# Two DMA transposes of the sums in flight, with their semaphore split by parity, and a new schedule for the ScalarE scan for full words

A Trainium2 kernel in raw Bass, reviewed for correctness before it was run.

## The reference

~~~python
import numpy as np
import jax
import jax.numpy as jnp
def _softmax(x, axis=-1):
    return jax.nn.softmax(x, axis=axis)
def _gelu(x):
    return jax.nn.gelu(x, approximate=True)
def _silu(x):
    return jax.nn.silu(x)
def _sigmoid(x):
    return jax.nn.sigmoid(x)
def _layernorm(x, axis=-1, eps=1e-05):
    m = jnp.mean(x, axis=axis, keepdims=True)
    v = jnp.var(x, axis=axis, keepdims=True)
    return (x - m) / jnp.sqrt(v + eps)
def _scatter_add(tgt, idx, src, axis=0):
    return tgt.at[idx].add(src)
def _segment_sum(src, seg, n):
    return jax.ops.segment_sum(src, seg, n)
kernel_name = 'mk_gnn_preln_d1_gnn_r8_5a9f36'
def setup_inputs(seed: int=0):
    np.random.seed(seed)
    _w = jnp.asarray
    def _rec_inputs():
        import jax
        import jax.numpy as jnp
        _gk = jax.random.key(seed)
        x = -0.000202 + 1 * jax.random.normal(jax.random.fold_in(_gk, 1), (6250, 64), jnp.float32)
        src = jax.random.randint(jax.random.fold_in(_gk, 2), (200000,), 0, 6250, jnp.int32)
        dst = jax.random.randint(jax.random.fold_in(_gk, 3), (200000,), 0, 6250, jnp.int32)
        _o = jnp.argsort(dst, stable=True)
        src = src[_o]
        dst = dst[_o]
        return (x, src, dst)
    x, src, dst = _rec_inputs()
    def _L0_gnn_setup():
        import jax, jax.numpy as jnp
        import numpy as np
        N_NODES = 12500
        N_EDGES = 200000
        D = 64
        def _ngcf_conv(x, W1, W2, src, dst, n_nodes):
            ones = jnp.ones(src.shape[0], dtype=x.dtype)
            deg_out = jnp.clip(jax.ops.segment_sum(ones, src, num_segments=n_nodes), 1.0)
            deg_in = jnp.clip(jax.ops.segment_sum(ones, dst, num_segments=n_nodes), 1.0)
            norm = jax.lax.rsqrt(deg_out[src] * deg_in[dst])
            h_src = x[src]
            h_dst = x[dst]
            msg = (h_src @ W1 + h_src * h_dst @ W2) * norm[:, None]
            agg = jax.ops.segment_sum(msg, dst, num_segments=n_nodes)
            return x @ W1 + agg
        key = jax.random.key(seed)
        ks = jax.random.split(key, 8)
        s = 1.0 / np.sqrt(D)
        return {'x': jax.random.normal(ks[0], (N_NODES, D), dtype=jnp.float32), 'edge_src': jax.random.randint(ks[1], (N_EDGES,), 0, N_NODES, dtype=jnp.int32), 'edge_dst': jax.random.randint(ks[2], (N_EDGES,), 0, N_NODES, dtype=jnp.int32), 'W1_1': jax.random.normal(ks[3], (D, D), dtype=jnp.float32) * s, 'W2_1': jax.random.normal(ks[4], (D, D), dtype=jnp.float32) * s, 'W1_2': jax.random.normal(ks[5], (D, D), dtype=jnp.float32) * s, 'W2_2': jax.random.normal(ks[6], (D, D), dtype=jnp.float32) * s}
    _L0_gnn_all = _L0_gnn_setup()
    _L0_gnn_in = {k: v for k, v in _L0_gnn_all.items() if k in ('W1_1', 'W2_1', 'W1_2', 'W2_2')}
    del _L0_gnn_all
    return {'x': x, 'src': src, 'dst': dst, 'L0_gnn_W1_1': _L0_gnn_in['W1_1'], 'L0_gnn_W2_1': _L0_gnn_in['W2_1'], 'L0_gnn_W1_2': _L0_gnn_in['W1_2'], 'L0_gnn_W2_2': _L0_gnn_in['W2_2']}
def reference(x, src, dst, L0_gnn_W1_1, L0_gnn_W2_1, L0_gnn_W1_2, L0_gnn_W2_2):
    import jax
    import jax.numpy as jnp
    def _L0_gnn_ref(x, edge_src, edge_dst, W1_1, W2_1, W1_2, W2_2):
        import jax, jax.numpy as jnp
        import numpy as np
        N_NODES = 12500
        N_EDGES = 200000
        D = 64
        def _ngcf_conv(x, W1, W2, src, dst, n_nodes):
            ones = jnp.ones(src.shape[0], dtype=x.dtype)
            deg_out = jnp.clip(jax.ops.segment_sum(ones, src, num_segments=n_nodes), 1.0)
            deg_in = jnp.clip(jax.ops.segment_sum(ones, dst, num_segments=n_nodes), 1.0)
            norm = jax.lax.rsqrt(deg_out[src] * deg_in[dst])
            h_src = x[src]
            h_dst = x[dst]
            msg = (h_src @ W1 + h_src * h_dst @ W2) * norm[:, None]
            agg = jax.ops.segment_sum(msg, dst, num_segments=n_nodes)
            return x @ W1 + agg
        n = x.shape[0]
        h = _ngcf_conv(x, W1_1, W2_1, edge_src, edge_dst, n)
        h = jax.nn.relu(h)
        h = _ngcf_conv(h, W1_2, W2_2, edge_src, edge_dst, n)
        return h
    h = jnp.maximum(_layernorm(x, axis=-1), 0.0)
    x = x + _L0_gnn_ref(h, src, dst, L0_gnn_W1_1, L0_gnn_W2_1, L0_gnn_W1_2, L0_gnn_W2_2)
    return x
_drawn_inputs = setup_inputs
def setup_inputs(seed=0):
    import zlib
    import numpy as np
    out = dict(_drawn_inputs(seed))
    spreads = {}
    factors = {}
    for name, (base, spread) in spreads.items():
        noise = np.random.default_rng([zlib.crc32(name.encode()), seed]).standard_normal(out[name].shape)
        drawn = base * np.exp(spread * noise) if base else spread * noise
        out[name] = jnp.asarray(drawn.astype(out[name].dtype))
    for name, factor in factors.items():
        out[name] = (out[name] * factor).astype(out[name].dtype)
    return out
~~~

## The kernel before

This version passed the check below.

Parts that the change does not touch are left out, as marked.

~~~python
from contextlib import ExitStack
import concourse.bass as bass
from concourse import mybir
from concourse.alu_op_type import AluOpType as ALU
FP32 = mybir.dt.float32
BF16 = mybir.dt.bfloat16
FP16 = mybir.dt.float16
FP8 = mybir.dt.float8e4
FP8E5 = mybir.dt.float8e5
I32 = mybir.dt.int32
U32 = mybir.dt.uint32
I16 = mybir.dt.int16
U16 = mybir.dt.uint16
ACT = mybir.ActivationFunctionType
AX = mybir.AxisListType
NODES, D, EDGES = 6250, 64, 200000
P, Q = 125, 50
BLOCKS = 49
WORDS = 16
PERWORD = 8
GROUPS = BLOCKS * WORDS
TILES, ROWS = 7, 112
PER_TILE = BLOCKS // TILES
SPAN = 320
WIDE = 384
STEPS = WIDE // 128
BSTEPS = WORDS * STEPS
LSTEPS = WORDS * 5 // 2
ULOWS = LSTEPS // 2
GRAIN = 16
ROWLEN = 1600
SROWS = EDGES // ROWLEN
SAMPLES = ROWLEN // GRAIN
WINDOW = SAMPLES + 1
LASTBEGIN = (EDGES - SPAN) // GRAIN
LOS_RING = 3
HOT_RING = 4
TURN_RING = 3
SLOTS = 18
FULL = 65535.0
EARLY_TILES = 4
EPS = 1e-5
UNIT = 2.0 ** -9
EDGE_UNIT = 2.0 ** -13
BOTH = 1.0 + 0x3C / 1024.0
# ... lines 46 to 48 left out
HPITCH = 56
PIECE = 7
HALF = 8 * (Q - 1)
COLS = HALF + Q - 1
UNITS = 2 * BLOCKS
USTEPS = BSTEPS // 2
UPT = 2 * PER_TILE
KEYLEN = BLOCKS * LSTEPS * 2
STACKLEN = 2 * PER_TILE * WIDE
MID = 24
LNQ = 10
EARLY = 26
LATE = 43
class Kit:
    pass
class Chain:
    def __init__(self, eng, sem):
        self.eng, self.sem, self.n = eng, sem, 0
    def __call__(self, ins):
        self.n += 1
        ins.then_inc(self.sem, 1)
        self.eng.wait_ge(self.sem, self.n)
def wait_alone(eng, sem, value, tally):
    eng.wait_ge(sem, value)
    eng.sem_inc(tally, 1)
def node_rows(dram, s, b0, b1):
    rows = 32
# ... lines 76 to 78 left out
def gnn(nc, x, src, dst, w1_1, w2_1, w1_2, w2_2, out):
    weights = (w1_1, w2_1, w1_2, w2_2)
    with ExitStack() as ctx:
        flag = ctx.enter_context(nc.sbuf_tensor("flag", [1, 1], I32))
# ... lines 83 to 88 left out
def fast_path(nc, c, x, src, dst, weights, out, flag):
    def sb(name, shape, dt):
        return c.enter_context(nc.sbuf_tensor(name, shape, dt))
    def ps(name, shape, dt=FP32):
        return c.enter_context(nc.psum_tensor(name, shape, dt))
    def sem(name):
        return c.enter_context(nc.semaphore(name))
    ptab = nc.dram_tensor("p_table", [PER_TILE * WORDS // 2, 5, 2, 128], BF16, kind="Internal").ap()
    rtab = nc.dram_tensor("rows_table", [ROWS, 3, WIDE], FP16, kind="Internal").ap()
# ... lines 98 to 195 left out
    pair = [work_f[:, (6 + 2 * i) * D:(8 + 2 * i) * D].rearrange("p (k f) -> p k f", k=2) for i in range(2)]
    halves_t = [work[:, (10 + 2 * i) * D:(12 + 2 * i) * D].bitcast(FP16).rearrange("p (k f) -> p k f", k=2) for i in range(TURN_RING)]
    split = [mixed[:, 2 * Q * 64 + 1024 + 256 * i:2 * Q * 64 + 1280 + 256 * i].bitcast(FP16) for i in range(2)]
    hots_flat = hots[:].rearrange("p a s c -> p (a s c)")
    beyond = hots_flat[:, 0:(Q - 1) * SLOTS].bitcast(BF16)
# ... lines 201 to 255 left out
    los_ready = sem("los_ready")
    slab_ready = sem("slab_ready")
    slab_saved = sem("slab_saved")
    dve_steps = sem("dve_steps")
    wabs_ready = sem("wabs_ready")
    bound_ready = sem("bound_ready")
    bound_read = sem("bound_read")
    var_ready = sem("var_ready")
    std_ready = sem("std_ready")
    rstd_ready = sem("rstd_ready")
    pool_steps = sem("pool_steps")
    stats_ready = sem("stats_ready")
    normed = sem("normed")
    h_ready = sem("h_ready")
    deg_ready = sem("deg_ready")
    deg_rooted = sem("deg_rooted")
    rdo_kept = sem("rdo_kept")
    deg_summed = sem("deg_summed")
    rdo_ready = sem("rdo_ready")
    scaled_ready = sem("scaled_ready")
    first_hi0_ready = sem("first_hi0_ready")
    hi0_ready = sem("hi0_ready")
    parts0_ready = sem("parts0_ready")
    tile_ready = sem("tile_ready")
    acc_ready = sem("acc_ready")
    hi_saved = sem("hi_saved")
    s_ready = sem("s_ready")
    clip_ready = sem("clip_ready")
    root_ready = sem("root_ready")
    pair_ready = sem("pair_ready")
    t_ready = sem("t_ready")
    t_hi_saved = sem("t_hi_saved")
    t_lo_saved = sem("t_lo_saved")
    t_saved = sem("t_saved")
    high_saved = sem("high_saved")
    low_saved = sem("low_saved")
    sums_turned = sem("sums_turned")
    rdi_ready = sem("rdi_ready")
    g_scale = sem("g_scale")
    h_scale = sem("h_scale")
    product_ready = sem("product_ready")
    z_ready = sem("z_ready")
    z_used = sem("z_used")
    g1_ready = sem("g1_ready")
    hi1_ready = sem("hi1_ready")
    parts1_ready = sem("parts1_ready")
    totals_ready = sem("totals_ready")
    totals_summed = sem("totals_summed")
    full_found = sem("full_found")
    span_ready = sem("span_ready")
    y_ready = sem("y_ready")
    h_turned = sem("h_turned")
    h_t_saved = sem("h_t_saved")
    own_ready = sem("own_ready")
    last_ready = sem("last_ready")
    y_out = sem("y_out")
    POSITIONS = 2 * BLOCKS
    BEGIN = {t: UPT * (t - 1) - 8 for t in range(2, TILES)}
    DECODE = {u0 + after: (t, step) for t, u0 in BEGIN.items() for step, after in enumerate((0, 1, 2, 8, 9))}
    DECODE.update({1: (1, 3), 2: (1, 4)})
    WEIGH_BESIDE = {2: 1, **{u0 // 2 + 5: t for t, u0 in BEGIN.items()}}
    FETCH_AFTER = {u0 - 6 + 2 * k: (t, k) for t, u0 in BEGIN.items() for k in range(2)}
    FIRST_SCALE, BOUND, SECOND_SCALE = 3, 6, 5
    STATS_BESIDE = [b for b in range(11, 34) if b not in WEIGH_BESIDE][:17]
    PER_BLOCK = 3
    MOMENTS = {58: 0, 59: 1, 60: 2}
    STD_AFTER, STD_BESIDE = 63, 34
    APPLY = 72
    NORM = {APPLY + i: (i % 2, i // 2) for i in range(2 * (BLOCKS // PIECE))}
    PIECES = ((0, 3), (3, 7), (7, 14), (14, 21), (21, 28), (28, 35), (35, 42), (42, 49))
    TOGETHER = 3
    SAVE_BESIDE = {3: UNITS - 2, 5: UNITS - 1}
    UNPACK_BESIDE = {b: (i // 4, i % 4) for i, b in enumerate((30, 31, 32, 33, *range(37, 45)))}
    def home(n):
        return n if n < 2 else (3, 4, 2)[n % 3]
    TURNS = {3: {20: 0, 32: 1}, 4: {18: 2}, 5: {8: 3, 44: 4}, 6: {30: 5},
             BLOCKS + 1: {}, BLOCKS + 2: {6: BLOCKS, 40: BLOCKS + 1}, BLOCKS + 3: {30: BLOCKS + 2}}
    WEIGHS = {3: {44: 0}, 4: {8: 1, 40: 2}, 5: {24: 3}, 6: {10: 4, 45: 5},
              BLOCKS + 1: {}, BLOCKS + 2: {18: BLOCKS}, BLOCKS + 3: {6: BLOCKS + 1, 45: BLOCKS + 2}}
    BY_DMA = ((6, BLOCKS - 4), (BLOCKS + 3, POSITIONS - 5))
    def by_dma(n):
        return any(first <= n <= last for first, last in BY_DMA)
    def dma_turned(n):
        return sum(max(0, min(n, last) - first + 1) for first, last in BY_DMA)
    def pe_turned(n):
        return n + 1 - dma_turned(n)
    def finished_beside(n):
        first, last = BY_DMA[n >= BLOCKS]
        if n <= first or n > last + 2:
            return (n - 1,)
        if n < first + 3:
            return ()
        return (n - 3,) if n <= last else (n - 3, n - 2) if n == last + 1 else (n - 2, n - 1)
    def t_saved_of(n):
        return pe_turned(n) - pe_turned(BLOCKS - 1)
    SPAN_OF = {7 * g + 10 + step: (g, step) for g in range(BLOCKS // 7) for step in range(3)}
    def span_ready_for(n):
        return (n - BLOCKS) // 7 + 1
    AHEAD = 26
    def bank(n):
        return slab[1] if n == TOGETHER else acc[n % 3]
    FULL_BESIDE = {BLOCKS + 1 + i: (i,) for i in range(BLOCKS - 6)}
    FULL_BESIDE.update({POSITIONS - 5 + i: (BLOCKS - 6 + 2 * i, BLOCKS - 5 + 2 * i) for i in range(3)})
    STORES = ((0, 16), (16, 32), (32, 42), (42, 48), (48, 49))
    def slots(m):
        return [((2 * m + i) // STEPS, (2 * m + i) % STEPS) for i in range(2)]
    def pairs_of(u):
        return (STEPS * (u + 1) + 1) // 2
    def made(u):
        return min(pairs_of(u) + 2 + min(u // 2, 2), UNITS * STEPS // 2)
    def pairs_beside(u):
        return range(made(u - 1) if u else 0, made(u))
    with nc.Block() as block:
        @block.sync
        def _(sp):
            def load_x():
                sp.wait_ge(x_zeroed, 1)
                for s in range(4):
                    for b0, b1 in ((0, BLOCKS - 1), (BLOCKS - 1, BLOCKS)):
                        part, n = node_rows(x, s, b0, b1)
                        sp.dma_start(x_sb[32 * s:32 * s + n, b0:b1], part).then_inc(x_in, 16)
            sp.dma_start(dst_i[0:120], dst_main[0:120]).then_inc(dst_in, 16)
            sp.dma_start(dst_i[120:SROWS], dst_main[120:SROWS]).then_inc(dst_in, 16)
            sp.wait_ge(dst_in, 32)
            for layer in range(2):
                for k in range(2):
                    sp.dma_start(wt[k * D:(k + 1) * D, layer], weights[2 * layer + k]).then_inc(w_in, 16)
            sp.wait_ge(stack_zeroed, 1)
            sp.wait_ge(early_rows_ready, 1)
            for j in range(2):
                sp.dma_start(stack[0:16, 0, j], rows[16 * j:16 * j + 16, 0]).then_inc(first_in[j], 16)
            sp.wait_ge(rows_ready, 1)
            sp.dma_start(stack[64:80, 0, 0], rows[0:16, 2]).then_inc(first_in[0], 16)
            sp.dma_start(rtab[32:ROWS], rows[32:ROWS]).then_inc(rows_out, 16)
            sp.wait_ge(rows_out, 16)
            for k in range(3):
                sp.dma_start(stack[32 * k:32 * k + 16, 0, 2:PER_TILE],
                             rtab[32:ROWS, k].rearrange("(j i) e -> i j e", i=16)).then_inc(stack_in, 16)
            def save_p(t, parities=range(2)):
# ... lines 395 to 404 left out
            def turn_keys(t):
                sp.wait_ge(p_out, 16 * 8 * t)
                sp.dma_start_transpose(keys[:, t * UPT * ULOWS:(t + 1) * UPT * ULOWS, :].rearrange("e s d -> e (s d)").unsqueeze(1),
                                       ptab.rearrange("i s d e -> (i s d) e")).then_inc(keys_in, 16)
            def save_rows(t):
                sp.wait_ge(rows_ready, t + 1)
                sp.wait_ge(stack_in, 48 * t)
                sp.dma_start(rtab, rows[:]).then_inc(rows_out, 16)
            for t in range(1, TILES):
                if t == 1:
                    save_p(t)
                    save_rows(t)
                    turn_keys(t)
                else:
                    save_p(t, (0,))
                    save_rows(t)
                    save_p(t, (1,))
                sp.wait_ge(rows_out, 16 * (t + 1))
                if t == 1:
                    sp.wait_ge(stack_zeroed, 1)
                else:
                    sp.wait_ge(diff_ready, STEPS * PER_TILE * (t - 1))
                for k in range(3):
                    sp.dma_start(stack[32 * k:32 * k + 16, t % 2],
                                 rtab[:, k].rearrange("(j i) e -> i j e", j=PER_TILE)).then_inc(stack_in, 16)
                if t == 1:
                    load_x()
                else:
                    turn_keys(t)
            sp.wait_ge(deg_ready, 1)
            for k in range(2):
                for half in range(2):
                    sp.dma_start(wt_twice[half * D:(half + 1) * D, k], weights[2 + k]).then_inc(w_in, 16)
            for n in (n for first, last in BY_DMA for n in range(first, last + 1)):
                sp.wait_ge(low_saved, dma_turned(n))
                sp.wait_ge(z_ready, n - 2)
                if dma_turned(n) > 1:
                    sp.wait_ge(sums_turned, 16 * (dma_turned(n) - 1))
                sp.dma_start_transpose(halves_t[n % TURN_RING], split[n % 2]).then_inc(sums_turned, 16)
            for b0, b1 in STORES:
                sp.wait_ge(y_ready, b1)
                for s in range(4 if b1 < BLOCKS - 1 else 2):
                    part, n = node_rows(out, s, b0, b1)
                    sp.dma_start(part, x_sb[32 * s:32 * s + n, b0:b1]).then_inc(y_out, 16)
            sp.wait_ge(y_out, 16 * 4 * len(STORES))
            sp.wait_ge(w_in, 64)
        @block.gpsimd
        def _(pool):
            nc.gpsimd.memset(prev_i[0:1], -1).then_inc(prev_set, 1)
            nc.gpsimd.iota(samples[:, SAMPLES:WINDOW], [[0, 1]], base=0, channel_multiplier=SAMPLES,
                           allow_small_or_imprecise_dtypes=True).then_inc(rows_numbered, 1)
            nc.gpsimd.iota(first, [[PERWORD, GROUPS]], base=0, channel_multiplier=0,
                           allow_small_or_imprecise_dtypes=True).then_inc(consts, 1)
            nc.gpsimd.iota(group0[:], [[PERWORD * ROWS, TILES]], base=0, channel_multiplier=PERWORD,
                           allow_small_or_imprecise_dtypes=True).then_inc(consts, 1)
            nc.gpsimd.iota(iota_p[:], [[1, 4], [4, 32]], base=0, channel_multiplier=0,
                           allow_small_or_imprecise_dtypes=True).then_inc(consts, 1)
            nc.gpsimd.iota(of_v[:, 1], [[1, Q - 1]], base=-MID, channel_multiplier=0,
                           allow_small_or_imprecise_dtypes=True).then_inc(consts, 1)
            nc.gpsimd.iota(part_i[:], [[0, 1]], base=0, channel_multiplier=1).then_inc(consts, 1)
            nc.gpsimd.iota(odd_i[:], [[0, 1]], base=0, channel_multiplier=1).then_inc(consts, 1)
            nc.gpsimd.iota(word_no[:], [[1, WORDS]], base=0, channel_multiplier=0,
                           allow_small_or_imprecise_dtypes=True).then_inc(consts, 1)
            nc.gpsimd.memset(identb[:], 0.0).then_inc(consts, 1)
            nc.gpsimd.memset(ident[:], 0.0).then_inc(consts, 1)
            pool.wait_ge(consts, 9)
            nc.gpsimd.affine_select(out=identb[:], in_=identb[:], compare_op=ALU.not_equal, fill=1.0,
                                    base=0, pattern=[[-1, 128]], channel_multiplier=1).then_inc(consts, 1)
            nc.gpsimd.memset(hist[:], 0).then_inc(hist_added, 1)
            nc.gpsimd.memset(words[:, :, Q - 1:Q, :], 0).then_inc(consts, 1)
            def fetch(t, k):
                nc.gpsimd.indirect_dma_start(
                    out=fine[t][:, k], out_offset=None, in_=(src_rows, dst_rows)[k],
                    in_offset=bass.IndirectOffsetOnAxis(ap=begin_i[:, t:t + 1], axis=0)).then_inc(fine_in[t][k] if t < 2 else later_in[k], 16)
            def add_degrees(b):
# ... lines 480 to 580 left out
            pool.wait_ge(rdo_kept, 1)
            for n in range(POSITIONS - 1):
                if n == BLOCKS:
                    low_part(n - 1)
# ... lines 585 to 593 left out
        def _(dve):
# ... lines 595 to 826 left out
            def low_turned(n):
                a = n % 2
                if by_dma(n):
                    dve.wait_ge(high_saved, dma_turned(n))
                    nc.vector.tensor_tensor(out=split[a][:, 128:256], in0=pair[a].rearrange("p k f -> p (k f)"),
                                            in1=split[a][:, 0:128], op=ALU.subtract).then_inc(low_saved, 1)
                    return
                dve.wait_ge(t_hi_saved, pe_turned(n))
                nc.vector.tensor_tensor(out=halves_t[n % TURN_RING][:, 1], in0=t_ps[a][:, 0:128], in1=halves_t[n % TURN_RING][:, 0],
                                        op=ALU.subtract).then_inc(t_lo_saved, 1)
            def finish(n):
# ... lines 838 to 884 left out
            low_turned(3)
            for n in range(TOGETHER + 1, POSITIONS + 1):
                for m in finished_beside(n):
                    finish(m)
                if n == BLOCKS:
                    dve.wait_ge(root_ready, BLOCKS)
                    nc.vector.tensor_reduce(out=totals[:, 1:2], in_=deg_in[:], axis=AX.X,
                                            op=ALU.add).then_inc(totals_ready, 1)
                if n < POSITIONS - 1:
                    if n >= BLOCKS:
                        dve.wait_ge(z_used, min(n - BLOCKS + 1, BLOCKS))
                    sums(n)
                    if n + 3 < POSITIONS:
                        unpack(n + 3, (0, 1))
                    if n < BLOCKS or by_dma(n):
                        low_turned(n)
                    if n + 3 < POSITIONS:
                        unpack(n + 3, (2, 3))
                    if n in SPAN_OF:
                        spans(*SPAN_OF[n])
                if n == POSITIONS - 2:
                    dve.wait_ge(own_ready, 1)
                    v(nc.vector.tensor_tensor(out=x_sb[:, BLOCKS - 1], in0=x_sb[:, BLOCKS - 1], in1=own_ps, op=ALU.add))
                    dve.wait_ge(full_found, BLOCKS)
                    nc.vector.tensor_reduce(out=totals[:, 2:3], in_=full, axis=AX.X, op=ALU.add).then_inc(totals_ready, 1)
                if n == POSITIONS - 1:
                    dve.wait_ge(acc_ready, n + 1)
                    nc.vector.tensor_scalar(s_t, bank(n)[:, 0:128], unscale1[:, 0:1], None,
# ... lines 913 to 922 left out
        def _(pe):
            def keep_running(count):
                for i in range(count):
                    nc.tensor.matmul(diff[1][:, 0, 0:128], identb[:], identb[:], start=True, stop=True)
            pe.wait_ge(consts, 10)
# ... lines 928 to 943 left out
            def weigh_hots(m):
                if m >= 2:
                    pe.wait_ge(weights_ready, m - 1)
                for bank, (u, k) in enumerate(slots(m)):
                    i, t, j = u % 2, u // UPT, u // 2 % PER_TILE
                    if i == 0 and k == 0:
# ... lines 950 to 965 left out
                    low = 5 * (group // 2) + (group % 2, 2, 3 + group % 2)[k]
                    place = (8 - group if u % 2 == 0 else group + 1) * BLOCKS
                    to = bass.AP(mine.tensor, mine.offset, [mine.ap[0], [place, 2], [1, BLOCKS]])
                    pairs = hots[:, u % HOT_RING, step, 0:BLOCKS].bitcast(FP8E5).rearrange("e (v k) -> e k v", k=2)
                    ins = nc.tensor.matmul(to, los[:, u // 2 % LOS_RING, u % 2 * ULOWS + low], pairs,
                                           start=(step == 0), stop=(step == USTEPS - 1), skip_group_check=True)
                ins.then_inc(slab_ready, 1)
            keep_running(36)
            turn()
            keep_running(92)
            pe.wait_ge(select_ready, 1)
            pe.wait_ge(begin_ready, 2)
            for u in range(UNITS):
                for m in pairs_beside(u):
                    weigh_hots(m)
                products(u)
                if u == BOUND:
                    pe.wait_ge(wabs_ready, 1)
                    pe.wait_ge(consts, 15)
                    nc.tensor.matmul(bound_ps, norms, wabs.rearrange("p k f -> p (k f)"), start=True, stop=True).then_inc(bound_ready, 1)
            pe.wait_ge(los_ready, BLOCKS)
            keep_running(34)
            def turn_pair(n):
                a = n % 2
                pe.wait_ge(pair_ready, n + 1)
                pe.wait_ge(product_ready, n + 1)
                if n >= 2:
                    pe.wait_ge(t_hi_saved, pe_turned(min(n - 2, BLOCKS - 1)))
                    pe.wait_ge(t_lo_saved, pe_turned(min(n - 2, BLOCKS - 1)))
                if t_saved_of(n - 2) > 0:
                    pe.wait_ge(t_saved, t_saved_of(n - 2))
                nc.tensor.transpose(t_ps[a][:, 0:128], pair[a].rearrange("p k f -> p (k f)"),
                                    ident[:]).then_inc(t_ready, 1)
            def weigh(n):
                a = n % 2
                if by_dma(n):
                    pe.wait_ge(sums_turned, 16 * dma_turned(n))
                elif n < BLOCKS:
                    pe.wait_ge(t_lo_saved, pe_turned(n))
                else:
                    pe.wait_ge(t_saved, t_saved_of(n))
                if n >= 2:
                    if n - 2 < BLOCKS:
                        pe.wait_ge(z_used, n - 1)
                    else:
                        pe.wait_ge(y_ready, n - 1 - BLOCKS)
                        pe.wait_ge(z_used, BLOCKS)
                if n < BLOCKS or by_dma(n):
                    w_parts = w0_parts if n < BLOCKS else w1_parts
                    for half in range(2):
                        for part in range(2):
                            ins = nc.tensor.matmul(turn_z[a][:, 0:D], halves_t[n % TURN_RING][:, half], w_parts[:, part],
                                                   start=(half + part == 0), stop=(half + part == 2))
                    ins.then_inc(z_ready, 1)
                else:
                    nc.tensor.matmul(turn_z[a][:, 0:D], pair_t[a], wt[:, 1], start=True, stop=True).then_inc(z_ready, 1)
            pe.wait_ge(tile_ready, TOGETHER)
            for i in range(len(PIECES) + 1):
                if i == 2:
                    keep_running(12)
                pe.wait_ge(parts0_ready, min(i + 1, len(PIECES)))
                for n, (q0, q1) in ((n, PIECES[i - (n == 2)]) for n in range(TOGETHER) if 0 <= i - (n == 2) < len(PIECES)):
                    for q in range(q0, q1):
                        ins = nc.tensor.matmul(bank(n)[:, 0:2 * D + 1], tiles[home(n)][:, q], parts0[:, q, 0:2 * D + 1],
                                               start=(q == 0), stop=(q == BLOCKS - 1))
                    if q1 == BLOCKS:
                        ins.then_inc(acc_ready, 1)
            pe.wait_ge(slab_saved, UNITS)
            for n in range(TOGETHER, POSITIONS):
                layer = n // BLOCKS
                turns, weighs = TURNS.get(n, {EARLY: n - 1}), WEIGHS.get(n, {LATE: n - 1})
                if n not in TURNS:
                    first, last = BY_DMA[layer]
# ... lines 1039 to 1051 left out
                for q in range(BLOCKS):
# ... lines 1053 to 1056 left out
                    if n == BLOCKS + 1 and q == AHEAD:
                        pe.wait_ge(parts1_ready, BLOCKS)
                        nc.tensor.matmul(bank(BLOCKS)[:, 0:width], tiles[home(BLOCKS)][:, BLOCKS - 1],
                                         parts1[:, BLOCKS - 1, 0:width], start=False, stop=True).then_inc(acc_ready, 1)
                    if n == POSITIONS - 1:
                        ins = nc.tensor.matmul(bank(n)[:, 0:128], parts1[:, q, 0:2 * D], tiles[home(n)][:, q],
                                               start=(q == 0), stop=(q == BLOCKS - 1))
                    else:
                        ins = nc.tensor.matmul(bank(n)[:, 0:width], tiles[home(n)][:, q], parts[:, q, 0:width],
                                               start=(q == 0), stop=(q == BLOCKS - 1))
                    if n == POSITIONS - 3 and q == EARLY - 16:
                        pe.wait_ge(z_used, BLOCKS)
                        for half in range(2):
                            turned_h = nc.tensor.matmul(h_turn_ps[half * D:(half + 1) * D], h[:, BLOCKS - 1], ident[:],
                                                        start=True, stop=True)
                        turned_h.then_inc(h_turned, 1)
                    if n == POSITIONS - 2 and q == EARLY + 8:
                        pe.wait_ge(h_t_saved, 1)
                        nc.tensor.matmul(own_ps, h_t[0:D], wt[0:D, 1], start=True, stop=True).then_inc(own_ready, 1)
                    if q in turns:
                        turn_pair(turns[q])
                    if q in weighs:
                        weigh(weighs[q])
                    if n == POSITIONS - 1 and q == LATE + 2:
                        pe.wait_ge(totals_ready, 2)
                        nc.tensor.matmul(sum_ps[0:1, 0:3], ones[:], totals[:], start=True,
                                         stop=True).then_inc(totals_summed, 1)
                if n != BLOCKS:
                    ins.then_inc(acc_ready, 1)
            n = POSITIONS - 1
            pe.wait_ge(w_in, 128)
            pe.wait_ge(y_ready, n - 1 - BLOCKS)
# ... lines 1089 to 1093 left out
        def _(act):
# ... lines 1095 to 1134 left out
            act.wait_ge(rows_ready, 1)
            act.dma_start(stack[64:80, 0, 1], rows[16:32, 2]).then_inc(first_in[1], 16)
            for u in range(UNITS):
                for m in pairs_beside(u):
                    save_weights(m)
                if u == STD_AFTER:
                    act.wait_ge(var_ready, 1)
                    act.wait_ge(consts, 15)
                    nc.scalar.activation(std[:], var[:], ACT.Sqrt, scale=1.0 / D,
                                         bias=eps[:, 0:1]).then_inc(std_ready, 1)
                if u < UNITS - 2:
                    save_words(u)
            act.wait_ge(deg_ready, 1)
            nc.scalar.activation(rdo[:], rdo[:], ACT.Sqrt, scale=SC0 ** -2).then_inc(deg_rooted, 1)
            for i, (q0, q1) in enumerate(PIECES):
                act.wait_ge(scaled_ready, i + 1)
                if i > 0:
                    nc.scalar.activation(parts0[:, q0:q1, 0:D], scaled[:, q0:q1], ACT.Relu).then_inc(hi0_ready, 1)
                if i in SAVE_BESIDE:
                    act.wait_ge(deg_summed, 3)
                    save_words(SAVE_BESIDE[i])
            def keep_positive(n):
                act.wait_ge(normed, BLOCKS // PIECE)
                nc.scalar.activation(h[:, n], h[:, n], ACT.Relu).then_inc(h_ready, 1)
            def save_t(n):
                act.wait_ge(t_ready, pe_turned(n))
                if n >= 2:
                    act.wait_ge(z_ready, n - 1)
                if n < BLOCKS:
                    nc.scalar.activation(halves_t[n % TURN_RING][:, 0], t_ps[n % 2][:, 0:128], ACT.Copy).then_inc(t_hi_saved, 1)
                else:
                    nc.scalar.activation(pair_t[n % 2], t_ps[n % 2][:, 0:128], ACT.Copy).then_inc(t_saved, 1)
            def save_high(n):
                act.wait_ge(pair_ready, n + 1)
                act.wait_ge(product_ready, n + 1)
                if by_dma(n - 2):
                    act.wait_ge(sums_turned, 16 * dma_turned(n - 2))
                nc.scalar.activation(split[n % 2][:, 0:128], pair[n % 2].rearrange("p k f -> p (k f)"),
                                     ACT.Copy).then_inc(high_saved, 1)
            def save_layer(n):
                act.wait_ge(g1_ready, n + 1)
                nc.scalar.activation(parts1[:, n, 0:D], g1[n % 2], ACT.Copy).then_inc(hi1_ready, 1)
                act.wait_ge(h_scale, n + 1)
                act.wait_ge(pair_ready, n + 1)
                act.wait_ge(product_ready, n + 1)
                nc.scalar.activation(h[:, n], turn_z[n % 2][:, 0:D], ACT.Relu, scale=rdi_h[:, n:n + 1]).then_inc(z_used, 1)
            def save_sums(n):
                b, a = n % BLOCKS, n % 2
                unscale = 1.0 / (SC0 * UNIT) if n < BLOCKS else unscale1[:, 0:1]
                if n >= BLOCKS and by_dma(n):
                    act.wait_ge(span_ready, span_ready_for(n))
                    unscale = unscale2[:, b:b + 1]
                if n == 0:
                    keep_positive(0)
                act.wait_ge(acc_ready, n + 1)
                if n >= 2:
                    act.wait_ge(s_ready, n - 1)
                nc.scalar.activation(s_hi[a], bank(n)[:, 0:D], ACT.Copy, scale=unscale).then_inc(hi_saved, 1)
                if n < BLOCKS:
                    nc.scalar.activation(deg_in[:, b:b + 1], bank(n)[:, 2 * D:2 * D + 1], ACT.Copy)
                    nc.scalar.activation(root_in[:, b:b + 1], bank(n)[:, 2 * D:2 * D + 1],
                                         ACT.Sqrt).then_inc(root_ready, 1)
                if n + 1 < BLOCKS:
                    keep_positive(n + 1)
            def find_full(b):
                if b >= 1:
                    act.wait_ge(full_found, b)
                nc.scalar.activation(beyond[:], words[:, b, 0:Q - 1].rearrange("p q s -> p (q s)"), ACT.Relu,
                                     bias=almost[:, 0:1], accum_out=full[:, b:b + 1]).then_inc(full_found, 1)
            for n in range(TOGETHER):
                save_sums(n)
            save_t(0)
            save_t(1)
            save_sums(3)
            save_layer(0)
            save_t(2)
            save_layer(1)
            save_layer(2)
            save_sums(4)
            save_t(3)
            save_layer(3)
            for n in range(TOGETHER + 2, POSITIONS):
                if n == POSITIONS - 2:
                    act.wait_ge(h_turned, 1)
                    nc.scalar.activation(h_t, h_turn_ps, ACT.Copy).then_inc(h_t_saved, 1)
                if not by_dma(n - 1):
                    save_t(n - 1)
                if n == BLOCKS:
                    save_layer(n - 1)
                if n < POSITIONS - 1:
                    save_sums(n)
                if n < BLOCKS:
                    for m in finished_beside(n):
                        save_layer(m)
                if by_dma(n):
                    save_high(n)
                if BLOCKS < n < POSITIONS - 2:
                    for b in FULL_BESIDE[n]:
                        find_full(b)
            for b0, b1 in STORES[-2:]:
                act.wait_ge(y_ready, b1)
                for s in range(2, 4):
                    part, n = node_rows(out, s, b0, b1)
                    act.dma_start(part, x_sb[32 * s:32 * s + n, b0:b1]).then_inc(y_out, 16)
def general_start(nc, c, x, src, dst, weights, out):
    kit = Kit()
    def sb(name, shape, dt, c=c):
        return c.enter_context(nc.sbuf_tensor(name, shape, dt))
    def ps(name, shape, c=c, dt=FP32):
        return c.enter_context(nc.psum_tensor(name, shape, dt))
    def sem(name, c=c):
        return c.enter_context(nc.semaphore(name))
    kit.sb, kit.ps, kit.sem = sb, ps, sem
    kit.src, kit.dst = src, dst
    kit.x_v = x.rearrange("(p q) f -> p (q f)", p=P)
    kit.out_v = out.rearrange("(p q) f -> p (q f)", p=P)
    kit.tally = sem("tally")
    kit.ident = sb("e_ident", [128, 128], FP32)
    kit.ones = sb("e_one", [128, 1], FP32)
    kit.wt = sb("e_wt", [128, 4, D], FP32)
    kit.h = sb("e_h", [128, Q, D], FP32)
    kit.rdo = sb("e_rdo", [128, Q], FP32)
    kit.rdi = sb("e_rdi", [128, Q], FP32)
    h, wt, ident = kit.h, kit.wt, kit.ident
    with ExitStack() as c1:
        sq = sb("e_sq", [P, Q, D], FP32, c1)
        mean = sb("e_mean", [P, Q], FP32, c1)
        var = sb("e_var", [P, Q], FP32, c1)
        loaded = sem("e_loaded", c1)
        steps = sem("e_steps", c1)
        squared = sem("e_squared", c1)
        var_ready = sem("e_var_ready", c1)
        std_ready = sem("e_std_ready", c1)
        centred = sem("e_centred", c1)
        pool_steps = sem("e_pool_steps", c1)
        with nc.Block() as block:
            @block.sync
            def _(sp):
                sp.dma_start(h[0:P].rearrange("p q f -> p (q f)"), kit.x_v).then_inc(loaded, 16)
                for n, w in enumerate(weights):
                    sp.dma_start(wt[0:D, n, :], w).then_inc(loaded, 16)
                sp.wait_ge(loaded, 80)
# ... lines 1277 to 1308 left out
def general_path(nc, kit):
# ... lines 1310 to 1312 left out
    TILES = EDGES // P
    gtab = nc.dram_tensor("g_table", [NODES, D], FP32, kind="Internal").ap()
    stab = nc.dram_tensor("s_table", [NODES + P, D], FP32, kind="Internal").ap()
    with ExitStack() as c:
# ... lines 1317 to 1353 left out
        def scatter(name, to, gather):
            with ExitStack() as c1:
# ... lines 1356 to 1366 left out
                PER_TILE = 48 if gather else 32
# ... lines 1368 to 1445 left out
        h_ready = sem("e_h_ready", c)
        for n, (to, r) in enumerate(((src, rdo), (dst, rdi))):
            scatter(f"e_deg{n}", to, False)
            with nc.Block() as block:
# ... lines 1450 to 1520 left out
_INS = ["x", "src", "dst", "L0_gnn_W1_1", "L0_gnn_W2_1", "L0_gnn_W1_2", "L0_gnn_W2_2"]
_OUTS = [((NODES, D), "float32")]
def kernel(**inputs):
# ... lines 1524 to 1529 left out
    for name in _INS:
        a = _np.ascontiguousarray(inputs[name])
        arrays[f"in_{name}_dram"] = a
        args.append(nc.dram_tensor(f"in_{name}_dram", a.shape, _mybir.dt.from_np(a.dtype), kind="ExternalInput").ap())
    for i, (shape, dtype) in enumerate(_OUTS):
        dt = _mybir.dt.from_np(_np.dtype(dtype))
        args.append(nc.dram_tensor(f"out_{i}_dram", shape, dt, kind="ExternalOutput").ap())
# ... lines 1537 to 1540 left out
~~~

## The change

The change lets the sync engine issue the DMA transpose of one position's fp16 high and low halves while the previous position's transpose is still running. Completion is counted on two semaphores that alternate, so a transpose waits only for the one two before it. The scan for saturated words is also rescheduled: four blocks are scanned beside positions 12, 20, 28 and 36 of the first layer. The other 45 follow one per position in the second layer, so no position near the end carries two.

~~~diff
--- before.py
+++ after.py
@@ -288,9 +288,9 @@
     t_lo_saved = sem("t_lo_saved")
     t_saved = sem("t_saved")
     high_saved = sem("high_saved")
     low_saved = sem("low_saved")
-    sums_turned = sem("sums_turned")
+    sums_turned = [sem(f"sums_turned{i}") for i in range(2)]
     rdi_ready = sem("rdi_ready")
     g_scale = sem("g_scale")
     h_scale = sem("h_scale")
     product_ready = sem("product_ready")
@@ -336,8 +336,11 @@
     def by_dma(n):
         return any(first <= n <= last for first, last in BY_DMA)
     def dma_turned(n):
         return sum(max(0, min(n, last) - first + 1) for first, last in BY_DMA)
+    def wait_turned(eng, count):
+        if count > 0:
+            eng.wait_ge(sums_turned[count % 2], 16 * ((count + 1) // 2))
     def pe_turned(n):
         return n + 1 - dma_turned(n)
     def finished_beside(n):
         first, last = BY_DMA[n >= BLOCKS]
@@ -353,10 +356,9 @@
         return (n - BLOCKS) // 7 + 1
     AHEAD = 26
     def bank(n):
         return slab[1] if n == TOGETHER else acc[n % 3]
-    FULL_BESIDE = {BLOCKS + 1 + i: (i,) for i in range(BLOCKS - 6)}
-    FULL_BESIDE.update({POSITIONS - 5 + i: (BLOCKS - 6 + 2 * i, BLOCKS - 5 + 2 * i) for i in range(3)})
+    FULL_BESIDE = {n: (i,) for i, n in enumerate((12, 20, 28, 36, *range(BLOCKS + 1, POSITIONS - 3)))}
     STORES = ((0, 16), (16, 32), (32, 42), (42, 48), (48, 49))
     def slots(m):
         return [((2 * m + i) // STEPS, (2 * m + i) % STEPS) for i in range(2)]
     def pairs_of(u):
@@ -437,11 +439,10 @@
                     sp.dma_start(wt_twice[half * D:(half + 1) * D, k], weights[2 + k]).then_inc(w_in, 16)
             for n in (n for first, last in BY_DMA for n in range(first, last + 1)):
                 sp.wait_ge(low_saved, dma_turned(n))
                 sp.wait_ge(z_ready, n - 2)
-                if dma_turned(n) > 1:
-                    sp.wait_ge(sums_turned, 16 * (dma_turned(n) - 1))
-                sp.dma_start_transpose(halves_t[n % TURN_RING], split[n % 2]).then_inc(sums_turned, 16)
+                wait_turned(sp, dma_turned(n) - 2)
+                sp.dma_start_transpose(halves_t[n % TURN_RING], split[n % 2]).then_inc(sums_turned[dma_turned(n) % 2], 16)
             for b0, b1 in STORES:
                 sp.wait_ge(y_ready, b1)
                 for s in range(4 if b1 < BLOCKS - 1 else 2):
                     part, n = node_rows(out, s, b0, b1)
@@ -998,9 +999,9 @@
                                     ident[:]).then_inc(t_ready, 1)
             def weigh(n):
                 a = n % 2
                 if by_dma(n):
-                    pe.wait_ge(sums_turned, 16 * dma_turned(n))
+                    wait_turned(pe, dma_turned(n))
                 elif n < BLOCKS:
                     pe.wait_ge(t_lo_saved, pe_turned(n))
                 else:
                     pe.wait_ge(t_saved, t_saved_of(n))
@@ -1167,9 +1168,9 @@
             def save_high(n):
                 act.wait_ge(pair_ready, n + 1)
                 act.wait_ge(product_ready, n + 1)
                 if by_dma(n - 2):
-                    act.wait_ge(sums_turned, 16 * dma_turned(n - 2))
+                    wait_turned(act, dma_turned(n - 2))
                 nc.scalar.activation(split[n % 2][:, 0:128], pair[n % 2].rearrange("p k f -> p (k f)"),
                                      ACT.Copy).then_inc(high_saved, 1)
             def save_layer(n):
                 act.wait_ge(g1_ready, n + 1)
@@ -1227,11 +1228,10 @@
                     for m in finished_beside(n):
                         save_layer(m)
                 if by_dma(n):
                     save_high(n)
-                if BLOCKS < n < POSITIONS - 2:
-                    for b in FULL_BESIDE[n]:
-                        find_full(b)
+                for b in FULL_BESIDE.get(n, ()):
+                    find_full(b)
             for b0, b1 in STORES[-2:]:
                 act.wait_ge(y_ready, b1)
                 for s in range(2, 4):
                     part, n = node_rows(out, s, b0, b1)
~~~

## The check

The check is the build for the chip, then a run in the instruction-level simulator with its race detector on. The run must end, and the outputs must be finite and agree with the reference within bounds. The ways it can end:

A. it passes
B. a data race: two accesses to the same memory (SBUF, PSUM or DRAM) that nothing orders, a PSUM bank conflict among them
C. a semaphore race: a wait that different increments can meet, or an increment or clear that is not ordered with a wait and can change what the wait sees
D. deadlock or hang: instructions wait on each other for ever, whether the build finds the cycle, the simulator stops, or the run times out
E. NaN or inf turns up in an output or on the way
F. wrong values: finite, but they differ from the reference by more than the check allows
G. a read of memory that was never written or still holds another tile's data, or an access out of bounds
H. the build refuses the kernel: no space, an operand or instruction that the hardware rules do not allow, or a check of the builder such as low-precision accumulation
I. the chip stops the program with an error

## The review, before the run

**Semaphore arithmetic.** `BY_DMA` is (6, 45) and (52, 93), so there are 40 + 42 = 82 transposes with counts c = 1..82. Transpose c increments `sums_turned[c % 2]` by 16. `wait_turned(count)` waits on the same parity for `16 * ((count + 1) // 2)`. Count 1 gives 16 on [1], count 2 gives 16 on [0], count 3 gives 32 on [1], and count 40 gives 320 on [0]. Each value equals the transposes of that parity up to that count. Counts -1 and 0 skip the wait. Both semaphores end at 41 × 16.

**Can a later transpose meet an earlier wait?** The Trainium skill's page "DMA: Bandwidth & Descriptors" warns that two in-flight DMAs sharing one semaphore can fill each other's count. Here SP runs `wait_turned(sp, dma_turned(n) - 2)` before issuing, so each semaphore has at most one transpose in flight. PE's wait for c therefore cannot be met by c+1 or c+2. ACT's wait for c-2 precedes `high_saved` for c, which precedes `low_saved` and the issue of c. That is closed as well.

**`split[n % 2]`.** Transpose n-2 reads it; ACT then DVE rewrite it.
- `save_high(n)` waits for the transpose of n-2.
- DVE's `low_turned(n)` waits `high_saved`, so it inherits that order.
- SP waits `low_saved`, so both halves are written before the read.
- At n = 52 and 53 no direct wait applies. The last readers were transposes 44 and 45. `weigh(44)` and `weigh(45)` waited for them, and ACT's waits on later PE progress (for example `acc_ready`) follow.

**`halves_t[n % 3]`.** Transposes n and n+1 write different slots. Slot reuse is against n-3. SP waits `z_ready >= n - 2`, so `weigh(0..n-3)` have finished, and those waited for their own transposes. For n = 52 the slot was last used by 46, and `z_ready >= 50` covers it. Nothing relied on transpose n-1 having completed.

**Transpose streams.** All the transposes shown are issued from SP. The skill's warning about corruption concerns different descriptor streams, so it does not apply here.

**Deadlock.** The SP wait is strictly weaker than before, and the ACT and PE waits name the same transposes. The moved scans wait only for ACT's own earlier scan.

**Scan counts.** `FULL_BESIDE` has 4 + len(range(50, 95)) = 49 entries for blocks 0..48, in order. ACT reaches all of them in its loop up to n = 97. The last is at n = 94, so DVE's `wait_ge(full_found, BLOCKS)` at n = 96 can be met. Consecutive writes of `beyond` stay ordered by `act.wait_ge(full_found, b)`.

**Scan inputs.** PE waits `slab_saved, UNITS` before position 3. ACT then waits `acc_ready`, so every block of `words` is complete long before n = 12. In layer 1 the scan at n now reads block n - 46, the same block that `unpack(n + 3, ...)` handles at that n. `words` must survive layer 0 for that second unpack, so unpacking should be read-only and the overlap is two reads. The unpack body is not shown.

**Scan outputs.** This is the place that deserves the least trust. `beyond` aliases the first 882 elements of `hots`. PE's last read of `hots` is in `products`, before the `acc_ready` that ACT has waited for, so that region is free at n = 12. `full` is used like a view and its definition is not shown. It was first written at n = 50 and is now first written at n = 12. If it lay over something live through layer 0, this would be a race or corruption. A place in memory that is dead after the histogram phase is likelier, beside `beyond`. `almost` is also defined out of sight, but it looks like an early constant, covered by ACT's earlier waits on `consts`.

**Others.** One more semaphore is unlikely to exhaust the 256 on the core, of which some are reserved. All visible uses of `sums_turned` are converted; a use in an omitted part would fail the build. Shapes, dtypes and values are unchanged.

Chances: A 0.79, B 0.10, C 0.02, D 0.02, E 0.005, F 0.025, G 0.015, H 0.02, I 0.005.

Forecast: A

## The result

The version passed the check. It also gave the right result on a Trainium2 chip.

## Why

**What changed in timing.** Before, SP waited for transpose c-1 before it issued transpose c. Now `wait_turned(sp, dma_turned(n) - 2)` lets c-1 and c run together. The safety rests on counts, on the two `split` buffers and on the three `halves_t` slots.

**Counts.** `BY_DMA` covers positions 6..45 and 52..93, so c runs from 1 to 82. Transpose c adds 16 to `sums_turned[c % 2]`. The wait asks the same semaphore for `16 * ((count + 1) // 2)`, which is 16 times the number of transposes of that parity up to c. Transpose c+2, the next on that semaphore, is issued only after c has finished. A full count can therefore come only from the transposes it names.

Keeping the single semaphore would have broken this. Take c = 3, with 1 and 2 complete at 32. If 3 has posted 12 and 4 has posted 4, a wait for 48 passes while part of 3 is still to land (not run). The Trainium skill's page "DMA: Bandwidth & Descriptors" describes this hazard for two DMAs in flight on one semaphore. Writing `count // 2` would also fail: count 3 would ask for 16, which transpose 1 already supplied (not run).

**`split[n % 2]`.** ACT waits for the transpose of n-2 in `save_high(n)`. DVE writes the other half after `high_saved`, and SP issues after `low_saved`. For n = 52 and 53 the test `by_dma(n - 2)` is false. There ACT has already run `save_t(48)`, whose `act.wait_ge(z_ready, n - 1)` asks for 47. That includes `weigh(45)`, and `weigh(44)` and `weigh(45)` waited for the last two transposes of the first run.

**`halves_t[n % TURN_RING]`.** Transposes n-1 and n write different slots. The last reader of the slot being reused is `weigh(n - 3)`, or `weigh(n - 6)` for n = 52, 53 and 54, and `sp.wait_ge(z_ready, n - 2)` covers it. With a ring of two, transpose n would overwrite the slot of n-2, whose `weigh` this wait does not cover (not run).

At the end of the first run, ACT takes over as writer. `save_t(46)` writes slot 1, last read by `weigh(43)`, and waits for `z_ready` 45. Transposes 44 and 45 use slots 2 and 0. `save_t(47)` writes slot 2 after `z_ready` 46, which includes `weigh(44)`.

**Scans.** `FULL_BESIDE` holds 4 + 45 = 49 blocks in order, the last at n = 94. DVE's `dve.wait_ge(full_found, BLOCKS)` stands in its trip n = 96. ACT's scan of block 48 comes earlier in ACT's own order and waits for nothing in that DVE trip. Ending the range one position sooner would give 48 scans, and DVE would wait for ever (not run).

The first scan now stands at n = 12. PE passed `pe.wait_ge(slab_saved, UNITS)` before position 3, after all its `products` reads of `hots`. ACT has waited for `acc_ready` beyond that point. So PE no longer reads the part of `hots` under `beyond`, and `words` is complete if `save_words`, whose body is omitted, writes it and raises `slab_saved`.

**Not settled by the visible lines.** The storage behind `full`, the setup of `almost`, and whether `unpack` only reads `words` are all in omitted lines. The pass shows that the race detector and the comparison found no conflict there; it does not show which lines ensure it.

## On a chip

A simulator pass does not show how two crossbar transposes in flight behave in silicon; the skill page on DMA reports silent corruption when they come from different streams, and all those in the code shown are issued from SP. The stated chip run gave the right result, but nothing shown says how often it was run or how the two transposes overlapped.

## The review in hindsight

The review was right. The step that decided it was "each semaphore has at most one transpose in flight", worked from the parity counts and SP's wait for c-2. That excludes the shared-count hazard that overlapping transposes would otherwise bring. The scan total of 49 and the slot argument from `z_ready >= n - 2` closed the remaining visible suspicions.

There is one gap. For `halves_t` the review checked transposes against earlier readers and the restart at n = 52, but not the end of the first run, where ACT again writes the ring in `save_t(46)` and `save_t(47)` and transpose 45 may still be in flight at the first of them. The slot numbers and `act.wait_ge(z_ready, n - 1)` settle it.

For n = 52 and 53 it leaned on "ACT's waits on later PE progress". The `z_ready` wait in `save_t(48)` is the more direct line. The doubts it kept, `full` and the `unpack` body, concern omitted code.

## What to carry to other kernels

When a change lets two DMAs fly at once and a wait is for one of them, not for their total, give each in-flight slot its own semaphore, and check that the next DMA on that semaphore is issued only after the previous one has fully landed. Then recount every buffer ring for the new depth, including the trips where the run of DMAs starts, stops and hands the ring to another engine. When work is moved earlier, count that its total still meets the final wait, and check that its inputs are complete and its borrowed memory is free at the new first trip.
